# A change to a kernel

A Trainium2 kernel in Tile. Each change is traced through the code before it is run; then its result is given, and at the end why.

## The inputs

From the reference program:

~~~python
kernel_name = 'mk_gnn_ffn_d4_gnn_r8_32a928'
~~~

The reference program's inputs, by name, type and shape:

~~~text
x: float32 [256, 768]
src: int32 [4096]
dst: int32 [4096]
edge_type_3: int32 [4096]
L0_gnn_query_embs: float32 [8, 64, 768]
L0_gnn_W_rel1: float32 [3, 768, 768]
L0_gnn_W_root1: float32 [768, 768]
L0_gnn_b1: float32 [768]
L0_gnn_W_rel2: float32 [3, 768, 768]
L0_gnn_W_root2: float32 [768, 768]
L0_gnn_b2: float32 [768]
L0_gnn_Wg: float32 [768, 1536]
L0_gnn_bg: float32 [768]
L0_gnn_Wq: float32 [768, 1536]
L0_gnn_bq: float32 [768]
L0_ffn_g1: float32 [768]
L0_ffn_b1: float32 [768]
L0_ffn_g2: float32 [768]
L0_ffn_b2: float32 [768]
L0_ffn_Wr: float32 [768]
L0_ffn_br: float32 []
L0_ffn_Wq: float32 [768, 768]
L0_ffn_bq: float32 [768]
L0_ffn_Wk: float32 [768, 768]
L0_ffn_bk: float32 [768]
L0_ffn_Wv: float32 [768, 768]
L0_ffn_bv: float32 [768]
L0_ffn_Wo: float32 [768, 768]
L0_ffn_bo: float32 [768]
L0_ffn_Wm: float32 [768, 768]
L0_ffn_bm: float32 [768]
L0_ffn_W1: float32 [768, 384]
L0_ffn_bf1: float32 [384]
L0_ffn_W2: float32 [384, 768]
L0_ffn_bf2: float32 [768]
L1_gnn_W1: float32 [768, 1024]
L1_gnn_a_src1: float32 [4, 256]
L1_gnn_a_dst1: float32 [4, 256]
L1_gnn_b1: float32 [1024]
L1_gnn_g1: float32 [1024]
L1_gnn_be1: float32 [1024]
L1_gnn_Wr1: float32 [768, 1024]
L1_gnn_br1: float32 [1024]
L1_gnn_W2: float32 [1024, 768]
L1_gnn_a_src2: float32 [1, 768]
L1_gnn_a_dst2: float32 [1, 768]
L1_gnn_b2: float32 [768]
L1_gnn_g2: float32 [768]
L1_gnn_be2: float32 [768]
L1_gnn_Wr2: float32 [1024, 768]
L1_gnn_br2: float32 [768]
L1_ffn_Wr: float32 [8, 768]
L1_ffn_Wi: float32 [8, 384, 768]
L1_ffn_bi: float32 [8, 384]
L1_ffn_Wo: float32 [8, 768, 384]
L1_ffn_bo: float32 [8, 768]
L2_gnn_W1: float32 [1024, 768]
L2_gnn_att_src1: float32 [8, 128]
L2_gnn_att_dst1: float32 [8, 128]
L2_gnn_b1: float32 [1024]
L2_gnn_W2: float32 [768, 1024]
L2_gnn_att_src2: float32 [1, 768]
L2_gnn_att_dst2: float32 [1, 768]
L2_gnn_b2: float32 [768]
L2_ffn_gate_w: float32 [8, 768]
L2_ffn_gate_b: float32 [8]
L2_ffn_W1: float32 [8, 768, 768]
L2_ffn_B1: float32 [8, 768]
L2_ffn_W3: float32 [8, 768, 768]
L2_ffn_B3: float32 [8, 768]
L2_ffn_W2: float32 [8, 384, 768]
L2_ffn_B2: float32 [8, 768]
L2_ffn_Ws1: float32 [768, 768]
L2_ffn_Bs1: float32 [768]
L2_ffn_Ws3: float32 [768, 768]
L2_ffn_Bs3: float32 [768]
L2_ffn_Ws2: float32 [384, 768]
L2_ffn_Bs2: float32 [768]
L3_gnn_W: float32 [64, 64]
L3_gnn_attn_l: float32 [1, 12, 64]
L3_gnn_attn_r: float32 [1, 12, 64]
L3_gnn_W_res: float32 [64, 64]
L3_ffn_W_qkv: float32 [2304, 768]
L3_ffn_b_qkv: float32 [2304]
L3_ffn_W_gate: float32 [8, 768]
L3_ffn_b_gate: float32 [8]
L3_ffn_A: float32 [8, 16, 768]
L3_ffn_B_lora: float32 [8, 2304, 16]
L3_ffn_W_proj: float32 [768, 768]
L3_ffn_b_proj: float32 [768]
~~~

## The kernel

This version passes the check below. Parts that the changes do not touch are left out, as marked.

~~~python
from contextlib import ExitStack
import concourse.bass as bass
import concourse.tile as tile
from concourse import mybir
from concourse._compat import with_exitstack
from concourse.masks import make_identity
F32 = mybir.dt.float32
BF16 = mybir.dt.bfloat16
F16 = mybir.dt.float16
I32 = mybir.dt.int32
AF = mybir.ActivationFunctionType
OP = mybir.AluOpType
# ... lines 13 to 15 left out
P = 128
N = 256
NC = 2
D = 768
KD = D // P
NE = 4096
NREL = 3
NB, LQ = 8, 64
RING, PIECE = 8, 3 * D
# ... lines 25 to 35 left out
COL_AT = {}
# ... lines 37 to 41 left out
SMALL_AT = {}
# ... lines 43 to 47 left out
def graph_ffn_stack_kernel(ctx: ExitStack, tc: tile.TileContext, a: dict, out: bass.AP):
    nc = tc.nc
    const = ctx.enter_context(tc.tile_pool(name="const", bufs=1))
    small = ctx.enter_context(tc.tile_pool(name="small", bufs=2))
    wpool = ctx.enter_context(tc.tile_pool(name="weights", bufs=RING))
# ... lines 53 to 57 left out
    def bank(name="ps"):
        turn[0] += 1
        return one_bank(("al", "sd", "al", "qy")[turn[0] % 4], name)
# ... lines 61 to 64 left out
        return psacc.tile([P, 2, 512], F32, tag="acc", name=name)
    def st(shape, name, dtype=F32, bufs=2):
        return small.tile(shape, dtype, tag=name, name=name, bufs=bufs)
    def load_piece(pool, src, name, tag="w", bufs=None):
        kc, M = src.shape[0] // P, src.shape[1]
        t = pool.tile([P, PIECE], F32, tag=tag, name=name, bufs=bufs)[:, :kc * M].rearrange("p (c n) -> p c n", c=kc)
        nc.sync.dma_start(t, src.rearrange("(c p) n -> p c n", p=P))
        return t
# ... lines 73 to 77 left out
    pin = tc.keep_in_program_order
    def mm_t(ps, w, lo, xT, kcs, start=True, stop=True, fixed=False):
# ... lines 80 to 83 left out
    def mm_n(acc, w, xT, kcs, c, m, stop=True):
# ... lines 85 to 100 left out
    def col(name, i):
        at = COL_AT[name] + i
# ... lines 103 to 106 left out
    ident = const.tile([P, P], F32, name="ident")
# ... lines 108 to 136 left out
    def rank_mask(v, n, k, name):
# ... lines 138 to 140 left out
        own = v[:, :, :, None].to_broadcast([P, NC, n, n])
# ... lines 142 to 147 left out
        mask = st([P, NC, n], name)
        nc.vector.tensor_scalar(mask, rank, float(k), None, op0=OP.is_lt)
# ... lines 150 to 163 left out
        ps = bank("ps_router")
# ... lines 165 to 171 left out
    def attention(pool, qT, kT, v, ctxT):
# ... lines 173 to 192 left out
        def mix(hp, pr):
# ... lines 194 to 207 left out
        ahead = [weigh(0), weigh(1)]
# ... lines 209 to 218 left out
    def gat(pool, xl, H, C, a2, cnt, neg, clamp, post, by_pair, ready=None, spread=None, fill=None):
# ... lines 220 to 223 left out
        spreads, zs, rs, pts, tps, accs, due = {}, {}, {}, {}, {}, {}, []
# ... lines 225 to 268 left out
        def mix(h, d):
            if d not in accs:
                accs[d] = acc2("gat_acc")
            for lo in range(h * C, (h + w) * C, wide):
                i, at, j = lo // half, lo % half, lo // C - h
# ... lines 274 to 308 left out
    def scaled(dst, acc, r, C, H, hs, d, plus):
# ... lines 310 to 313 left out
        for h in hs:
            i, at, s = h * C // half, h * C % half, slice(h * C, (h + 1) * C)
# ... lines 316 to 327 left out
    held = ctx.enter_context(tc.tile_pool(name="keep", bufs=1, space=bass.MemoryType.DRAM))
    def bias_store(pool, name, n, w):
        at, m = COL_AT[name], w * 8 * n
        ps = bank("ps_b")
# ... lines 332 to 355 left out
    kept = held.tile([P, NC, N], F32, name="kept")
    dram = rel_ctx.enter_context(tc.tile_pool(name="dram", bufs=2, space=bass.MemoryType.DRAM))
    with tc.tile_pool(name="g0", bufs=1) as g0, tc.tile_pool(name="g0t", bufs=2) as g0t, \
            tc.tile_pool(name="g0s", bufs=3) as g0s, tc.tile_pool(name="g0w", bufs=5) as g0w:
# ... lines 360 to 364 left out
        xn = wtile("xn", (NC, D))
        hT = feature_tile("xT")
        ahead = [spread_of(x, D, c) for c in range(NC)]
# ... lines 368 to 387 left out
        pieces = [(r, c, i) for r in range(NREL) for c in range(NC) for i in range(2)]
        with tc.tile_pool(name="graph", bufs=1) as gp, tc.tile_pool(name="onehot", bufs=5) as oh:
# ... lines 390 to 401 left out
            accs = [acc2(f"cnt_acc{s}") for s in range(NC)]
            last = NE // P - 1
# ... lines 404 to 534 left out
        def blend(hT, qiT, nT, qy, c):
            cs = slice(c * P, (c + 1) * P)
            als = []
            def take():
                for i in range(2):
                    als.append(g0s.tile([P, 576], F32, tag="stg", name="al")[:, :384])
                    pin(nc.scalar.copy(als[i], al_ps[c][i]))
            first, gap = (3, 9) if c == 0 else (2, 1)
            later(1, take)
            for t in range(3):
                ks = slice(t * 2, t * 2 + 2)
                at = 256 if c == 0 or t != 1 else 0
# ... lines 547 to 561 left out
                def mix(th=th, old=old, new=new, sg=sg):
# ... lines 563 to 588 left out
        for layer in range(2):
# ... lines 590 to 593 left out
            gT = feature_tile("gT")
# ... lines 595 to 638 left out
            def total(b, f, g):
# ... lines 640 to 644 left out
            waiting, before = [], None
            for n, (b, f) in enumerate(units):
                q = qT[:, f, b * LQ:(b + 1) * LQ]
                if n % 3 == 2:
                    at = (n // 3) % 4 * LQ
# ... lines 650 to 652 left out
                if n % 3 != 2:
                    pin(nc.gpsimd.tensor_tensor(g, g, q[:, None, :].to_broadcast([P, NPB, LQ]), OP.mult))
                    waiting.append((b, f, g))
# ... lines 656 to 662 left out
                before = late[1]
# ... lines 664 to 667 left out
            hT, more = nT, []
            if layer == 0:
# ... lines 670 to 672 left out
                more = [(r, c, i) for c in range(NC) for r in range(NREL) for i in range(2)]
# ... lines 674 to 687 left out
    rows = ctx.enter_context(tc.tile_pool(name="rows", bufs=5))
    masks = ctx.enter_context(tc.tile_pool(name="masks", bufs=1))
# ... lines 690 to 692 left out
    cnt1 = masks.tile([P, NC, N], F32, name="cnt1")
# ... lines 694 to 703 left out
    with tc.tile_pool(name="f0", bufs=4) as f0, tc.tile_pool(name="f0t", bufs=5) as f0t, \
            tc.tile_pool(name="f0a", bufs=3) as f0a:
# ... lines 706 to 715 left out
        ahead = [spread_of(hs, D, c) for c in range(NC)]
# ... lines 717 to 719 left out
        before = f0a.tile([P, NC, N], F32, name="before", bufs=1)
# ... lines 721 to 724 left out
        ps = bank("ps_score")[:, :N]
# ... lines 726 to 728 left out
        at = SMALL_AT["L0_ffn_br"]
        nc.scalar.activation(sc, ps, AF.Sigmoid, bias=smalls[:, at:at + 1])
        own = f0a.tile([P, NC], F32, name="own", bufs=1)
        mask = f0a.tile([P, NC], F32, name="mask", bufs=1)
        keep = f0a.tile([P, NC], F32, name="keep", bufs=1)
        wcol = f0a.tile([P, NC], F32, name="wcol", bufs=1)
        for c in range(NC):
            t1 = f0a.tile([P, N], F32, name="t1", bufs=2)
            t2 = f0a.tile([P, N], F32, name="t2", bufs=2)
            nc.vector.tensor_tensor(t1[:, :P], sc[:, c * P:(c + 1) * P], ident, OP.mult)
            nc.vector.tensor_reduce(own[:, c:c + 1], t1[:, :P], AX.X, OP.add)
            nc.vector.tensor_scalar(t1, sc, own[:, c:c + 1], None, op0=OP.is_lt)
            nc.vector.scalar_tensor_tensor(t2, sc, own[:, c:c + 1], before[:, c, :], op0=OP.is_equal, op1=OP.mult)
            nc.vector.tensor_tensor(t1, t1, t2, OP.add)
            nc.vector.tensor_reduce(mask[:, c:c + 1], t1, AX.X, OP.add)
        top = float(max(1, int(round(0.15 * N))))
        nc.vector.tensor_scalar(keep, mask, top, None, op0=OP.is_ge)
        nc.vector.tensor_scalar(mask, mask, top, None, op0=OP.is_lt)
# ... lines 747 to 750 left out
        nc.vector.tensor_scalar(wcol, own, tot, None, op0=OP.mult)
        ps = bank("ps_pool")
# ... lines 753 to 759 left out
        for dst, wn in ((aT, "L0_ffn_Wq"), (kT, "L0_ffn_Wk")):
            w = load_w(a[wn], "w_qk")
            for o in range(KD):
                ps = bank("ps_qk")[:, :N]
                mm_t(ps, w, o * P, nT, KD)
                if dst is aT:
# ... lines 766 to 777 left out
        nc.vector.tensor_scalar(neg, cnt, 0.0, -BIG, op0=OP.is_equal, op1=OP.mult)
        nc.vector.tensor_copy(cnt1, cnt)
        for d in range(NC):
            nc.vector.tensor_tensor(cnt1[:, d, d * P:(d + 1) * P], cnt[:, d, d * P:(d + 1) * P], ident, OP.add)
        nc.vector.tensor_scalar(neg1, cnt1, 0.0, -BIG, op0=OP.is_equal, op1=OP.mult)
# ... lines 783 to 788 left out
        for c in range(NC):
# ... lines 790 to 792 left out
            nc.vector.tensor_scalar(ao[:, c, :], ao[:, c, :], mask[:, c:c + 1], None, op0=OP.mult)
# ... lines 794 to 798 left out
        accs = []
        for c in range(NC):
            accs.append(acc2("m_acc"))
            mm_n(accs[c], w, mT, KD, c, D)
        for c in range(NC):
            acc = accs[c]
# ... lines 805 to 811 left out
        for o in range(3):
            ps = bank("ps_f1")[:, :N]
# ... lines 814 to 820 left out
        xn = normed()
        for c in range(NC):
# ... lines 823 to 825 left out
            norm(x, xn, D, c)
    def plan(tiles):
        base, room, jump, more = [0] * 8, [0] * 8, [0] * 8, []
        for u, parts in enumerate(tiles):
            at = u * P
            for r, first, n in parts:
                if first == 0:
                    base[r] = at
                assert base[r] + first == at
                room[r] += n
                at += n
        for r in range(8):
            if room[r] < min(N, 2 * N // (r + 1)):
                jump[r] = (len(tiles) + len(more)) * P - room[r] - base[r]
                more.append(r)
        return base, room, jump, more
    def ranked(pool, mask):
        def tmp(shape, name, dtype=F32):
            return pool.tile(shape, dtype, name=name)
        ps = bank("ps_pos")
        for c in range(NC):
            for q in range(c + 1):
                pin(nc.tensor.matmul(ps[:, c * 8:(c + 1) * 8], upper if q == c else ones, mask[:, q, :],
                                     start=q == 0, stop=q == c))
        for q in range(NC):
            pin(nc.tensor.matmul(ps[:, 16:24], ones, mask[:, q, :], start=q == 0, stop=q == NC - 1))
        known = tmp([P, 24], "known")
        nc.vector.tensor_copy(known, ps[:, :24])
        total = known[:, 16:24]
        gt, eq = tmp([P, 8, 8], "rank_gt"), tmp([P, 8, 8], "rank_eq")
        other = total[:, None, :].to_broadcast([P, 8, 8])
        own = total[:, :, None].to_broadcast([P, 8, 8])
        nc.vector.tensor_tensor(gt, other, own, OP.is_gt)
        nc.vector.tensor_tensor(eq, other, own, OP.is_equal)
# ... lines 860 to 863 left out
        is_r = tmp([P, 8, 8], "is_r")
        nc.vector.scalar_tensor_tensor(is_r, rank[:, None, :].to_broadcast([P, 8, 8]), float(P),
                                       by_128[:, :, None].to_broadcast([P, 8, 8]), op0=OP.mult, op1=OP.is_equal)
        nc.vector.tensor_tensor(gt, is_r, by_128[:, None, :].to_broadcast([P, 8, 8]), OP.mult)
# ... lines 868 to 870 left out
        return known[:, :16].rearrange("p (c e) -> p c e", c=NC), total, is_r, who
    def dispatch(pool, plan_t, mask, before, total, is_r):
# ... lines 873 to 875 left out
        for i in range(3):
            nc.vector.tensor_tensor(q[:, i], is_r.rearrange("p r e -> p e r"),
                                    plan_t[:, i, None, :].to_broadcast([P, 8, 8]), OP.mult)
        of = tmp([P, 3, 8], "of_expert")
        nc.vector.tensor_reduce(of, q, AX.X, OP.add)
        full = tmp([P, 8], "over_e")
        nc.vector.tensor_tensor(full, total, of[:, 1], OP.is_gt)
        any_f = tmp([P, 1], "over_f")
        nc.vector.tensor_reduce(any_f, full, AX.X, OP.max)
        over = tmp([P, 1], "over", I32)
        nc.vector.tensor_copy(over, any_f)
        base, room, jump = (of[:, i, None, :].to_broadcast([P, NC, 8]) for i in range(3))
        v = tmp([P, NC, 8], "row_v")
        nc.vector.tensor_tensor(v, before, room, OP.is_ge)
        nc.vector.tensor_tensor(v, v, jump, OP.mult)
        nc.vector.tensor_tensor(v, v, base, OP.add)
        nc.vector.tensor_tensor(v, v, before, OP.add)
        lo, hi = tmp([P, NC, 8], "row_lo"), tmp([P, NC, 8], "row_hi")
        nc.vector.scalar_tensor_tensor(lo, mask, -8192.0, v, op0=OP.mult, op1=OP.add)
        nc.vector.scalar_tensor_tensor(hi, mask, 8192.0, v, op0=OP.mult, op1=OP.add)
        ends = tmp([P, NC, 2], "row_ends")
        nc.vector.tensor_reduce(ends[:, :, 0], lo, AX.X, OP.min)
        nc.vector.tensor_reduce(ends[:, :, 1], hi, AX.X, OP.max)
# ... lines 899 to 926 stand in the diff
            return rows, weights, mixT
        is_e = tmp([72, 8], "is_e", BF16)
        t = tmp([72, 8, 8], "is_e8")
        nc.vector.tensor_tensor(t, is_r[:72], sel[:, None, :].to_broadcast([72, 8, 8]), OP.mult)
        with nc.allow_low_precision("sums of one 1 and seven 0"):
            nc.vector.tensor_reduce(is_e, t, AX.X, OP.add)
        return places, is_e, over, rest
    def find(pool, places, first, n, name):
        hot = wide("hot").bitcast(BF16).rearrange("p (q m) -> p q m", q=4)[:, :, :n * P]
        for c in range(NC):
            for j in range(2):
                nc.vector.tensor_scalar(hot[:, c * 2 + j, :], count_up[:, :n * P], float(first), places[:, c, j:j + 1],
                                        op0=OP.add, op1=OP.is_equal)
        ps = bank("ps_slot")
        for u in range(n):
            for q in range(4):
                pin(nc.tensor.matmul(ps[:, u:u + 1], hot[:, q, u * P:(u + 1) * P], token[:, q // 2:q // 2 + 1],
                                     start=q == 0, stop=q == 3))
        slots = pool.tile([P, n], I32, name=name)
        nc.vector.tensor_copy(slots, ps[:, :n])
        return slots
    def down_t(acc, gT, w, c, cwT, b):
        for i in range(2):
            for k in range(3):
                pin(nc.tensor.matmul(acc[:, i, :384], gT[:, k, c * P:(c + 1) * P], w(k, i * 384, (i + 1) * 384),
# ... lines 952 to 954 left out
    def take_rows(dst, table, index):
        nc.gpsimd.indirect_dma_start(dst, None, table, bass.IndirectOffsetOnAxis(index, 0))
    def tile_t(pool, xg, name):
        t = pool.tile([P, KD, P], F32, name=name)
        for k in range(0, KD, 3):
            ps = bank("ps_xg")[:, :384].rearrange("p (k n) -> p k n", k=3)
            for j in range(3):
                pin(nc.tensor.transpose(ps[:, j, :], xg[:, (k + j) * P:(k + j + 1) * P], ident))
            nc.scalar.copy(t[:, k:k + 3, :], ps)
        return t
    def first_rows(pool, places, name):
        at = pool.tile([P, NC, P], F32, name="first_at")
        for c in range(NC):
            nc.vector.tensor_scalar(at[:, c, :], count_up[:, :P], places[:, c, 0:1], None, op0=OP.is_equal)
            nc.vector.scalar_tensor_tensor(at[:, c, :], count_up[:, :P], places[:, c, 1:2], at[:, c, :],
                                           op0=OP.is_equal, op1=OP.add)
        t = pool.tile([P, KD, P], F32, name=name)
        for k in range(0, KD, 3):
            ps = bank("ps_xg")[:, :384].rearrange("p (k n) -> p k n", k=3)
            for j in range(3):
                for c in range(NC):
                    pin(nc.tensor.matmul(ps[:, j, :], xn[:, c, (k + j) * P:(k + j + 1) * P], at[:, c, :],
                                         start=c == 0, stop=c == NC - 1))
            nc.scalar.copy(t[:, k:k + 3, :], ps)
        return t
    def by_parts(ps, parts, xT, k, ws, lo, hi, start, stop):
        at = 0
        for r, _, n in parts:
            pin(nc.tensor.matmul(ps[at:at + n, :], xT[:, k, at:at + n], ws[r](k, lo, hi), start=start, stop=stop))
            at += n
    def down_tile(gT, ws, parts, y):
        for i in range(2):
            ps = bank("ps_y")[:, :384]
            for k in range(3):
                by_parts(ps, parts, gT, k, ws, i * 384, (i + 1) * 384, k == 0, k == 2)
            nc.scalar.copy(y[:, i * 384:(i + 1) * 384], ps)
    def add_rows(gathered, ys, rows, weights):
        table = ys.rearrange("u p d -> (u p) d")
        for c in range(NC):
            for j in range(2):
# ... lines 995 to 1006 stand in the diff
    moe = ctx.enter_context(tc.tile_pool(name="moe", bufs=1))
    sel = moe.tile([72, 8], F32, name="sel")
    b13 = moe.tile([72, 2, D], BF16, name="b13_rows")
    bi = moe.tile([72, 1, 384], BF16, name="bi_rows")
    def pick(pool, is_e, parts):
        t = pool.tile([72, P], BF16, name="own")
        at = 0
        for r, _, n in parts:
            nc.vector.tensor_copy(t[:, at:at + n], is_e[:, r:r + 1].to_broadcast([72, n]))
            at += n
        return t
    def turned(pool, g):
        gT = pool.tile([P, 3, P], F32, name="g_turned")
        ps = bank("ps_g")[:, :384].rearrange("p (k n) -> p k n", k=3)
        for k in range(3):
            pin(nc.tensor.transpose(ps[:, k, :], g[:, k * P:(k + 1) * P], ident))
        nc.scalar.copy(gT, ps)
        return gT
    def finish(pool, to, gT, ws, parts):
        y = pool.tile([P, D], F32, tag="y", name="y")
        down_tile(gT, ws, parts, y)
        if to is not None:
            nc.scalar.dma_start(to, y)
        return y
    def nth(who, r):
        return nc.values_load(who[0:1, r:r + 1], [SP], min_val=0, max_val=7, **UNCHECKED)
# ... lines 1033 to 1040 stand in the diff
                    return
                loaded[key] = load()
                keys.append(key)
                at[0] += 1
        def done(*keys):
            freed.update(keys)
            pump()
        return loaded, pump, done
# ... lines 1049 to 1054 stand in the diff
    ones = moe.tile([P, P], F32, name="ones")
    count_up = moe.tile([P, 7 * P], F16, name="count_up")
    token = moe.tile([P, NC], BF16, name="token")
    by_128 = moe.tile([P, 8], F32, name="by_128")
    def constants(pool):
# ... lines 1060 to 1066 stand in the diff
                    if r == 0 or value != values[r - 1]:
                        nc.gpsimd.memset(plans[i][:, j, r:], float(value))
        nc.vector.memset(sel, 0.0)
        for g in range(3):
            r = slice(g * 32, g * 32 + 8)
            nc.vector.tensor_copy(sel[r], ident[r, g * 32:g * 32 + 8])
# ... lines 1073 to 1075 left out
        nc.vector.tensor_copy(count_up, up_i)
# ... lines 1077 to 1085 left out
    with tc.tile_pool(name="g1", bufs=1) as g1, tc.tile_pool(name="g1a", bufs=2) as g1a:
# ... lines 1087 to 1089 left out
        turn_chunk(xn, h0T, KD, 0)
        turn_chunk(xn, h0T, KD, 1)
# ... lines 1092 to 1099 left out
        for c in range(NC):
            acc = acc2("xl_acc")
            mm_n(acc, w, h0T, KD, c, hc)
            for i in range(2):
                nc.scalar.copy(xl[:, c, i * 512:(i + 1) * 512], acc[:, i, :])
# ... lines 1105 to 1109 left out
        def put(c, acc):
            nc.scalar.copy(halves(r1[:, c, :]), acc)
# ... lines 1112 to 1119 left out
        gat(g1a, xl, 4, 256, a2, cnt1, neg1, OP.add, post, False, fill=fill,
# ... lines 1121 to 1124 left out
        ahead = [spread_of(h1, hc, c) for c in range(NC)]
# ... lines 1126 to 1129 left out
        for c in range(NC):
            norm(h1, h1, hc, c, g_row, b_row, ahead[c])
            nc.vector.scalar_tensor_tensor(h1[:, c, :], h1[:, c, :], 0.0, r1[:, c, :], op0=OP.max, op1=OP.add)
        for c in range(NC):
# ... lines 1134 to 1136 left out
            nc.scalar.copy(halves(xl2[:, c, :]), acc[:, :, :384])
# ... lines 1138 to 1157 left out
        gat(g1a, xl2, 1, D, a2, cnt1, neg1, OP.add, post, False, fill=fill,
# ... lines 1159 to 1161 left out
        xn = normed()
        for c in range(NC):
            norm(x, xn, D, c)
    def add_acc(acc, c):
        nc.vector.tensor_tensor(halves(x[:, c, :]), acc[:, :, :384], halves(x[:, c, :]), OP.add)
    def weights_t(pool, cw, n, name):
        cwT = pool.tile([n, N], F32, name=name)
        nc.vector.memset(cwT, 1.0)
        ps = bank("ps_cw")
        for c in range(NC):
            nc.tensor.transpose(ps[:8, c * P:(c + 1) * P], cw[:, c, :], ident)
        nc.vector.tensor_copy(cwT[:8, :], ps[:8, :N])
        return cwT
    with tc.tile_pool(name="f1", bufs=1) as f1, tc.tile_pool(name="f1a", bufs=2) as f1a:
        table = held.tile([N, D], F32, name="table1")
        nc.gpsimd.dma_start(table.rearrange("(c p) d -> p c d", p=P), xn)
        xT = f1.tile([P, KD, N], F32, name="xT2")
        for c in range(NC):
            turn_chunk(xn, xT, KD, c)
        bo = f1.tile([8, D], F32, name="bo1")
        nc.gpsimd.dma_start(bo, a["L1_ffn_bo"])
# ... lines 1183 to 1195 stand in the diff
            return f1a.tile([P, D], F32, tag="rows", name=name, bufs=4)
        ys = results[0]
        def take(index):
            xg = gathered("xg")
            take_rows(xg, table, index)
            return xg
        def views(parts, kind):
            return {r: (lambda k, lo, hi, t=loaded[r, kind]: t[:, k, lo:hi]) for r, _, _ in parts}
        def up(xgT, parts, own):
            ps = acc2("up_acc")[:, 0, :384]
            pin(nc.tensor.matmul(ps, own, bi[:, 0, :], start=True, stop=False))
            ws = views(parts, "wi")
            for k in range(KD):
                by_parts(ps, parts, xgT, k, ws, 0, 384, False, k == KD - 1)
            g = f1a.tile([P, 384], F32, name="g1")
            nc.scalar.activation(g, ps, AF.Gelu)
            return g
        last_use = {}
        for u, parts in enumerate(TILES1):
            for r, _, _ in parts:
                last_use[r] = u
# ... lines 1217 to 1234 stand in the diff
        cwT = weights_t(f1, cw, 8, "cwT1")
        end = len(TILES1) - 1
        last = None
# ... lines 1238 to 1257 stand in the diff
            accs.append(acc2("moe_acc"))
# ... lines 1259 to 1265 stand in the diff
        xT = g2.tile([P, 8, N], F32, tag="t", name="xT3")[:, :KD, :]
        w = load_w(a["L2_gnn_W1T"], "w_g3")
        xl = g2.tile([P, NC, hc], F32, tag="l", name="xl3")
        asrc, adst, b1 = row("L2_gnn_att_src1"), row("L2_gnn_att_dst1"), row("L2_gnn_b1")
        a2 = st([P, 2, NC, 8], "gat_a8")
        for c in range(NC):
            turn_chunk(xn, xT, KD, c)
        for c in range(NC):
            acc = acc2("xl3_acc")
            mm_n(acc, w, xT, KD, c, hc)
            for i in range(2):
                nc.scalar.copy(xl[:, c, i * 512:(i + 1) * 512], acc[:, i, :])
# ... lines 1278 to 1294 left out
        for c in range(NC):
            acc = acc2("xl4_acc")
            mm_n(acc, w, h1T, 8, c, D)
            nc.scalar.copy(halves(xl2[:, c, :]), acc[:, :, :384])
            if c == 0:
                dots(g2a, a2, xl2, 0, 1, D, (asrc, adst), (0,))
        xn = normed()
        def post(d, hs, acc, rs):
            scaled(x, acc, rs, D, 1, hs, d, x[:, d, :])
            norm(x, xn, D, d)
        gat(g2a, xl2, 1, D, a2, cnt, neg, OP.add, post, False,
            ready=lambda h: dots(g2a, a2, xl2, 1, 1, D, (asrc, adst), (0,)))
    with tc.tile_pool(name="f2", bufs=1) as f2, tc.tile_pool(name="f2a", bufs=2) as f2a:
        table = held.tile([N, D], F32, name="table2")
        nc.gpsimd.dma_start(table.rearrange("(c p) d -> p c d", p=P), xn)
        xT = f2.tile([P, KD, N], F32, name="xT4")
        for c in range(NC):
            turn_chunk(xn, xT, KD, c)
        b2 = f2.tile([9, D], F32, name="b2")
        nc.gpsimd.dma_start(b2[0:8, :], a["L2_ffn_B2"])
        nc.gpsimd.dma_start(b2[8:9, :], a["L2_ffn_Bs2"].partition_broadcast(1))
        cw = router(xT, a["L2_ffn_gate_wT"])
        def up(o, w1, w3, xT, n, b1, b3, gT):
            p1, p3 = (bank(f"ps_e{i}")[:, :2 * n].rearrange("p (k n) -> p k n", k=2) for i in range(2))
# ... lines 1319 to 1321 left out
            h = f2a.tile([P, 2, 384], F32, tag="h2", name="hsw")[:, :, :n]
# ... lines 1323 to 1329 left out
            sgm = f2a.tile([P, 384], F32, tag="sgm2", name="sgm")[:, :n]
            nc.scalar.activation(sgm, h[:, 0, :], AF.Sigmoid, scale=1.702)
            nc.vector.scalar_tensor_tensor(gT[:, o, :], h[:, 1, :], 1.0, h[:, 0, :], op0=OP.add, op1=OP.mult)
            nc.vector.tensor_tensor(gT[:, o, :], gT[:, o, :], sgm, OP.mult)
        ws = [load_w(a[n], "w_s") for n in ("L2_ffn_Ws1", "L2_ffn_Ws3")]
        gs = f2.tile([P, 3, N], F32, name="gs")
        def up_shared(o):
            up(o, *ws, xT, N, lambda i: col("L2_ffn_Bs1", i), lambda i: col("L2_ffn_Bs3", i), gs)
        softmax8(cw)
        normalize8(cw)
        at = SMALL_AT["L2_ffn_gate_b"]
        s8 = st([P, NC, 8], "s8")
        nc.vector.tensor_tensor(s8, cw, smalls[:, None, at:at + 8].to_broadcast([P, NC, 8]), OP.add)
        sg = st([P, NC, 4], "sg")
        nc.vector.tensor_reduce(sg, s8.rearrange("p c (g j) -> p c g j", g=4), AX.X, OP.add)
        gm = rank_mask(sg, 4, 2, "mask4")
        gneg = st([P, NC, 4], "gneg")
        nc.vector.tensor_scalar(gneg, gm, 1.0, BIG, op0=OP.subtract, op1=OP.mult)
        s4 = s8.rearrange("p c (g j) -> p (c g) j", g=4)
        for t, op in ((gm, OP.mult), (gneg, OP.add)):
            nc.vector.tensor_tensor(s4, s4, t.rearrange("p c g -> p (c g)")[:, :, None].to_broadcast([P, NC * 4, 2]), op)
# ... lines 1351 to 1361 stand in the diff
            if kind == "2":
                return load_piece(f2a, src, "w_down", "down", DOWN)
            h = int(kind[1])
            src = src[h * 384:(h + 1) * 384, :]
            if ring is not None:
                return load_piece(f2a, src, "w_down", "down", DOWN)
            return load_piece(wpool, src, "w_e")
        DOWN, pieces = 3, []
        for parts in TILES2:
            for kind in ("10", "11", "30", "31", "2"):
                for r, first, _ in parts:
# ... lines 1373 to 1380 stand in the diff
        ys = results[1]
        def take(index):
            xg = gathered("xg")
            take_rows(xg, table, index)
            return xg
        last_use = {}
        for u, parts in enumerate(TILES2):
            for r, _, _ in parts:
                last_use[r] = u
        def free(u, kind):
            done(*[(r, kind) for r, _, _ in TILES2[u] if last_use[r] == u])
        def views(parts, kind):
            if kind == "2":
                return {r: (lambda k, lo, hi, t=loaded[r, kind]: t[:, k, lo:hi]) for r, _, _ in parts}
            return {r: (lambda k, lo, hi, r=r: loaded[r, f"{kind}{k // 3}"][:, k % 3, lo:hi]) for r, _, _ in parts}
        def up_tile(acc, xgT, parts, n, own, ks, u=None):
# ... lines 1397 to 1399 left out
            ws = views(parts, "13"[n])
            for k in ks:
                for i in range(2):
                    by_parts(acc[:, i, :384], parts, xgT, k, ws, i * 384, (i + 1) * 384, False, k == KD - 1)
                if k % 3 == 2 and u is not None:
                    free(u, f"{'13'[n]}{k // 3}")
        def gated(acc, h):
            nc.vector.tensor_tensor(h, acc[:, :, :384], h, OP.mult)
            nc.vector.tensor_scalar(h[:, 0, :], h[:, 0, :], 7.0, None, op0=OP.min)
            sgm = f2a.tile([P, 384], F32, tag="sgm2", name="sgm2")
            nc.scalar.activation(sgm, h[:, 0, :], AF.Sigmoid, scale=1.702)
            nc.vector.tensor_scalar(h[:, 1, :], h[:, 1, :], 7.0, -7.0, op0=OP.min, op1=OP.max)
            nc.vector.scalar_tensor_tensor(h[:, 1, :], h[:, 1, :], 1.0, h[:, 0, :], op0=OP.add, op1=OP.mult)
            nc.vector.tensor_tensor(sgm, h[:, 1, :], sgm, OP.mult)
            return sgm
        def first_factor(acc):
            h = f2a.tile([P, 2, 384], F32, tag="h2", name="h2")
# ... lines 1417 to 1422 stand in the diff
            for j, r in enumerate(more):
                parts = [(r, 0, P)]
                index[r] = nth(who, r)
                own = pick(f2a, is_e, parts)
                xgT = tile_t(f2a, take(slots[:, j:j + 1]), "xgT")
                for n in range(2):
                    acc = acc2("more_acc")
                    for h in range(2):
                        loaded[r, f"{'13'[n]}{h}"] = load(r, f"{'13'[n]}{h}", f2a)
                        up_tile(acc, xgT, parts, n, own, range(h * 3, h * 3 + 3))
                    if n == 0:
                        h2 = first_factor(acc)
                loaded[r, "2"] = load(r, "2")
# ... lines 1436 to 1455 stand in the diff
            if last is not None:
                gT = turned(f2a, last)
            if u < end:
                xgT = tile_t(f2a, xg, "xgT")
            acc = acc2("up3_acc")
            up_tile(acc, now, parts, 1, own, range(3), u)
            if last is not None:
                finish(f2a, ys[u - 1], gT, views(TILES2[u - 1], "2"), TILES2[u - 1])
                free(u - 1, "2")
            up_tile(acc, now, parts, 1, own, range(3, 6), u)
            last = gated(acc, h)
        add_rows(gathered, ys, rows2, w2s)
        ws2 = views([("s", 0, P)], "2")["s"]
        accs = []
        for c in range(NC):
            accs.append(acc2("moe2_acc"))
# ... lines 1472 to 1478 stand in the diff
        for i, n in enumerate(("L3_gnn_WT", "L3_gnn_WresT")):
            for j in range(2):
                nc.scalar.dma_start(bd[j * 64:(j + 1) * 64, i, j * 64:(j + 1) * 64], a[n])
        own = g3.tile([P, KD, 2, 2], F32, name="own3")
        nc.vector.memset(own, 0.0)
# ... lines 1484 to 1492 left out
        for c in range(NC):
            turn_chunk(xn, xT, KD, c)
        a2 = st([P, 2, NC, 12], "gat_a12")
        ps = bank("ps_a2")
# ... lines 1497 to 1505 left out
        pieces = [(i, c) for i in range(2) for c in range(NC)]
        def piece():
            i, c = pieces.pop(0)
# ... lines 1509 to 1512 left out
            pin(nc.scalar.copy(halves((ft, res)[i][:, c, :]), acc[:, :, :384]))
        def spread(h, w, ps):
# ... lines 1515 to 1517 left out
            for _ in range(2 if pieces else 0):
# ... lines 1519 to 1527 left out
        gat(g3a, ft, 12, 64, a2, cnt, neg, OP.max, post, True, spread=spread)
        xn = last_xn
    with tc.tile_pool(name="f3", bufs=1) as f3, tc.tile_pool(name="f3a", bufs=3) as f3a:
        xT = f3.tile([P, KD, N], F32, name="xT6")
        for c in range(NC):
            turn_chunk(xn, xT, KD, c)
# ... lines 1534 to 1536 left out
        cw = router(xT, a["L3_ffn_W_gateT"])
        at = SMALL_AT["L3_ffn_b_gate"]
        nc.vector.tensor_tensor(cw, cw, smalls[:, None, at:at + 8].to_broadcast([P, NC, 8]), OP.add)
        softmax8(cw)
        normalize8(cw)
        mask = rank_mask(cw, 8, 2, "mask8")
        nc.vector.scalar_tensor_tensor(cw.rearrange("p c e -> p (c e)"), cw.rearrange("p c e -> p (c e)"), 2.0,
                                       mask.rearrange("p c e -> p (c e)"), op0=OP.mult, op1=OP.mult)
        ad = f3.tile([P, NC, P], F32, name="ad")
        ps = bank("ps_ad").rearrange("p (c n) -> p c n", c=4)
# ... lines 1547 to 1549 left out
        for c in range(NC):
            nc.vector.tensor_tensor(ad[:, c, :].rearrange("p (e r) -> p e r", e=8),
                                    ps[:, c, :].rearrange("p (e r) -> p e r", e=8),
                                    cw[:, c, :, None].to_broadcast([P, 8, 16]), OP.mult)
        adT = f3.tile([P, N], F32, name="adT")
        ps = bank("ps_adT")[:, :N]
        for c in range(NC):
            nc.tensor.transpose(ps[:, c * P:(c + 1) * P], ad[:, c, :], ident)
        nc.scalar.copy(adT, ps)
        aT = f3.tile([P, KD, N], F32, name="aT6")
        kT = f3.tile([P, KD, N], F32, name="kT6")
        for i, dst in enumerate((aT, kT)):
            w = load_w(a["L3_ffn_W_qkvT"][:, i * D:(i + 1) * D], "w_qk3")
            for o in range(KD):
                ps = bank("ps_qk3")[:, :N]
# ... lines 1565 to 1593 left out
def _laid_out(inputs):
    import numpy as np
    i = {k: np.asarray(v) for k, v in inputs.items()}
    def split(w, axis):
        return np.concatenate([np.take(w, range(0, w.shape[axis], 2), axis), np.take(w, range(1, w.shape[axis], 2), axis)], axis)
    a = {}
    for n in ("x", "src", "dst", "edge_type_3", "L0_gnn_W_rel1", "L0_gnn_W_root1", "L0_gnn_W_rel2", "L0_gnn_W_root2",
# ... lines 1601 to 1604 left out
              "L2_ffn_W2", "L2_ffn_B2", "L2_ffn_Ws2", "L2_ffn_Bs2", "L3_ffn_b_proj"):
# ... lines 1606 to 1614 left out
    a["L1_ffn_WiT"] = i["L1_ffn_Wi"].transpose(0, 2, 1)
    a["L1_ffn_WoT"] = i["L1_ffn_Wo"].transpose(0, 2, 1)
# ... lines 1617 to 1630 left out
    as_col = dict(i)
# ... lines 1632 to 1637 left out
def kernel(**inputs):
# ... lines 1639 to 1642 left out
    for name, v in _laid_out(inputs).items():
        arrays[f"in_{name}"] = v
        args[name] = nc.dram_tensor(f"in_{name}", v.shape, mybir.dt.from_np(v.dtype), kind="ExternalInput").ap()
    out = nc.dram_tensor("out_0", (N, D), F32, kind="ExternalOutput").ap()
# ... lines 1647 to 1650 left out
~~~

## The check

Each version is built for the chip and then run in the instruction-level simulator with its race detector on. The run must end, and the outputs must be finite and agree with the reference within bounds. A version can fail by a data race, a semaphore race, a deadlock, NaN or inf, wrong values, a read of memory that it has not written, or a refusal by the build. The simulator fills memory that was never written with NaN and refuses most reads of bytes that still belong to an earlier tile. Tile gives a tile its slot at its first write; tiles of one tag take their slots in the order in which the code first writes them, while other ready work may be reordered; a deadlock over slots is found when the kernel is built.

## Change 1, to the kernel above

~~~diff
--- before.py
+++ after.py
@@ -899,28 +899,29 @@
         places = tmp([P, NC, 2], "places")
         nc.vector.tensor_scalar(places[:, :, 0], ends[:, :, 0], 8192.0, None, op0=OP.add)
         nc.vector.tensor_scalar(places[:, :, 1], ends[:, :, 1], -8192.0, None, op0=OP.add)
-        def rest(cw, last):
+        def rest(cw, first, n):
             weights = tmp([P, NC, 2], "row_w")
             for i, t in enumerate((lo, hi)):
                 nc.vector.tensor_tensor(t, t, ends[:, :, i, None].to_broadcast([P, NC, 8]), OP.is_equal)
                 nc.vector.tensor_tensor(t, t, cw, OP.mult)
                 nc.vector.tensor_reduce(weights[:, :, i], t, AX.X, OP.add)
             rel = tmp([P, NC, 2], "row_rel")
-            nc.vector.tensor_scalar(rel, places, float(last * P), None, op0=OP.subtract)
+            nc.vector.tensor_scalar(rel, places, float(first * P), None, op0=OP.subtract)
             mix = neg1.rearrange("p c (j n) -> p c j n", j=2)
-            for c in range(NC):
-                for j in range(2):
-                    nc.vector.tensor_scalar(mix[:, c, j, :], count_up[:, :P], rel[:, c, j:j + 1], weights[:, c, j:j + 1],
-                                            op0=OP.is_equal, op1=OP.mult)
-            nc.vector.tensor_tensor(mix[:, :, 0, :], mix[:, :, 0, :], mix[:, :, 1, :], OP.add)
-            ps = bank("ps_mix")[:, :N]
-            for c in range(NC):
-                nc.tensor.transpose(ps[:, c * P:(c + 1) * P], mix[:, c, 0, :], ident)
-            mixT = cnt1[:, 0, :]
-            nc.scalar.copy(mixT, ps)
+            mixT = [cnt1[:, u, :] for u in range(n)]
+            for u in range(n):
+                for c in range(NC):
+                    for j in range(2):
+                        nc.vector.tensor_scalar(mix[:, c, j, :], count_up[:, u * P:(u + 1) * P], rel[:, c, j:j + 1],
+                                                weights[:, c, j:j + 1], op0=OP.is_equal, op1=OP.mult)
+                nc.vector.tensor_tensor(mix[:, :, 0, :], mix[:, :, 0, :], mix[:, :, 1, :], OP.add)
+                ps = bank("ps_mix")[:, :N]
+                for c in range(NC):
+                    nc.tensor.transpose(ps[:, c * P:(c + 1) * P], mix[:, c, 0, :], ident)
+                nc.scalar.copy(mixT[u], ps)
             kept = tmp([P, NC, 2], "row_kept")
             nc.vector.tensor_scalar(kept, rel, 0.0, None, op0=OP.is_lt)
-            nc.vector.scalar_tensor_tensor(kept, rel, float(P), kept, op0=OP.is_ge, op1=OP.add)
+            nc.vector.scalar_tensor_tensor(kept, rel, float(n * P), kept, op0=OP.is_ge, op1=OP.add)
             nc.vector.tensor_tensor(weights, weights, kept, OP.mult)
             rows = tmp([P, NC, 2], "rows", I32)
             nc.vector.tensor_tensor(rows, places, kept, OP.mult)
@@ -995,12 +996,14 @@
                 y = gathered("yg")
                 take_rows(y, table, rows[:, c, j:j + 1])
                 nc.vector.scalar_tensor_tensor(x[:, c, :], y, weights[:, c, j:j + 1], x[:, c, :], op0=OP.mult, op1=OP.add)
+    def mix_in(acc, y, mixT, c, stop=False):
+        for i in range(2):
+            pin(nc.tensor.matmul(acc[:, i, :384], mixT[:, c * P:(c + 1) * P], y[:, i * 384:(i + 1) * 384],
+                                 start=False, stop=stop))
     def end_tiles(accs, y, mixT):
         xn = normed()
         for c in range(NC):
-            for i in range(2):
-                pin(nc.tensor.matmul(accs[c][:, i, :384], mixT[:, c * P:(c + 1) * P], y[:, i * 384:(i + 1) * 384],
-                                     start=False, stop=True))
+            mix_in(accs[c], y, mixT, c, True)
             add_acc(accs[c], c)
             norm(x, xn, D, c)
         return xn
@@ -1033,8 +1036,8 @@
     def stream(pieces, held_by_others):
         loaded, freed, rings, at = {}, set(), {"w": [None] * (RING - len(held_by_others)) + held_by_others}, [0]
         freed.add(None)
-        def pump():
-            while at[0] < len(pieces):
+        def pump(upto=None):
+            while at[0] < len(pieces if upto is None else pieces[:upto]):
                 key, ring, bufs, load = pieces[at[0]]
                 keys = rings.setdefault(ring, [])
                 if len(keys) >= bufs and keys[len(keys) - bufs] not in freed:
@@ -1049,6 +1052,7 @@
     TILES1 = [[(0, 0, 128)], [(0, 128, 64), (7, 0, 64)], *[[(r, 0, 128)] for r in range(1, 5)], [(5, 0, 64), (6, 0, 64)]]
     TILES2 = [[(0, 0, 128)], [(0, 128, 64), (7, 0, 64)], [(1, 0, 128)], [(3, 0, 64), (4, 0, 64)], [(2, 0, 128)],
               [(5, 0, 64), (6, 0, 64)]]
+    MIXED = (2, 1)
     plans = [moe.tile([P, 3, 8], F32, name=f"plan{i}") for i in range(2)]
     results = [held.tile([len(t) + len(plan(t)[3]), P, D], F32, name=f"ys{i}") for i, t in enumerate((TILES1, TILES2))]
     upper = moe.tile([P, P], F32, name="upper")
@@ -1060,7 +1064,7 @@
         zero = pool.tile([P, D], F32, name="zero")
         nc.gpsimd.memset(zero, 0.0)
         for i, tiles in enumerate((TILES1, TILES2)):
-            more = results[i][len(tiles) - 1:]
+            more = results[i][len(tiles) - MIXED[i]:]
             nc.gpsimd.dma_start(more.rearrange("u p d -> p u d"), zero[:, None, :].to_broadcast([P, more.shape[0], D]))
             for j, values in enumerate(plan(tiles)[:3]):
                 for r, value in enumerate(values):
@@ -1183,13 +1187,14 @@
         cw = router(xT, a["L1_ffn_WrT"])
         mask = rank_mask(cw, 8, 2, "mask8")
         before, total, is_r, who = ranked(f1, mask)
-        def load(r, kind):
+        def load(r, kind, pool=wpool, *ring):
             if kind == "wi":
                 index[r] = nth(who, r)
-            return load_piece(wpool, a["L1_ffn_WiT" if kind == "wi" else "L1_ffn_WoT"][index[r]], kind)
+            return load_piece(pool, a["L1_ffn_WiT" if kind == "wi" else "L1_ffn_WoT"][index[r]], kind, *ring)
         index = {}
         loaded, pump, done = stream([((r, kind), "w", RING, lambda r=r, kind=kind: load(r, kind)) for parts in TILES1
                                      for kind in ("wi", "wo") for r, first, _ in parts if first == 0], [])
+        pump(4)
         places, is_e, over, rest = dispatch(f1, plans[0], mask, before, total, is_r)
         more = plan(TILES1)[3]
         def gathered(name):
@@ -1217,18 +1222,18 @@
         def free(u, kind):
             done(*[(r, kind) for r, _, _ in TILES1[u] if last_use[r] == u])
         xgT = first_rows(f1, places, "first_xgT")
+        slots1 = find(f1, places, P, len(TILES1) - 1, "slots1")
         count = nc.values_load(over[0:1, 0:1], min_val=0, max_val=1, **UNCHECKED)
         with tc.If(count > 0, preferred_fallthrough_block=False):
             slots = find(f1, places, len(TILES1) * P, len(more), "slots1_more")
             for j, r in enumerate(more):
                 parts = [(r, 0, P)]
                 for kind in ("wi", "wo"):
-                    loaded[r, kind] = load(r, kind)
+                    loaded[r, kind] = load(r, kind, f1a, "more", 2)
                 g = up(tile_t(f1a, take(slots[:, j:j + 1]), "xgT"), parts, pick(f1a, is_e, parts))
                 finish(f1a, ys[len(TILES1) + j], turned(f1a, g), views(parts, "wo"), parts)
             index.clear()
         pump()
-        slots = find(f1, places, P, len(TILES1) - 1, "slots1")
         softmax8(cw)
         nc.vector.tensor_tensor(cw, cw, mask, OP.mult)
         normalize8(cw)
@@ -1238,20 +1243,21 @@
         for u, parts in enumerate(TILES1):
             now = xgT
             if u < end:
-                xg = take(slots[:, u:u + 1])
+                xg = take(slots1[:, u:u + 1])
             if u == 0:
-                rows1, w1s, mixT = rest(cw, end)
+                rows1, w1s, mixT = rest(cw, end - 1, 2)
             g = up(now, parts, pick(f1a, is_e, parts))
             free(u, "wi")
+            if u == end:
+                add_rows(gathered, ys, rows1, w1s)
             if last is not None:
                 gT = turned(f1a, last)
             if u < end:
                 xgT = tile_t(f1a, xg, "xgT")
             if last is not None:
-                finish(f1a, ys[u - 1], gT, views(TILES1[u - 1], "wo"), TILES1[u - 1])
+                y = finish(f1a, ys[u - 1] if u < end else None, gT, views(TILES1[u - 1], "wo"), TILES1[u - 1])
                 free(u - 1, "wo")
             last = g
-        add_rows(gathered, ys, rows1, w1s)
         gT = turned(f1a, last)
         accs = []
         for c in range(NC):
@@ -1259,7 +1265,9 @@
             for i in range(2):
                 pin(nc.tensor.matmul(accs[c][:, i, :384], cwT[:, c * P:(c + 1) * P], bo[:, i * 384:(i + 1) * 384],
                                      start=True, stop=False))
-        xn = end_tiles(accs, finish(f1a, None, gT, views(parts, "wo"), parts), mixT)
+        for c in range(NC):
+            mix_in(accs[c], y, mixT[0], c)
+        xn = end_tiles(accs, finish(f1a, None, gT, views(parts, "wo"), parts), mixT[1])
     with tc.tile_pool(name="g2", bufs=1) as g2, tc.tile_pool(name="g2a", bufs=2) as g2a:
         hc = 1024
         split = bias_load(g2, b13, stored["L2_ffn_B1"], 6, 2)
@@ -1351,11 +1359,10 @@
         mask = rank_mask(s8, 8, 2, "mask8")
         up_shared(0)
         before, total, is_r, who = ranked(f2, mask)
-        places, is_e, over, rest = dispatch(f2, plans[1], mask, before, total, is_r)
         index = {}
         def load(r, kind, ring=None):
             if r == "s":
-                return load_piece(f2a, a["L2_ffn_Ws2"], "w_down", "down", DOWN)
+                return load_piece(wpool, a["L2_ffn_Ws2"], "w_s2")
             if r not in index:
                 index[r] = nth(who, r)
             src = a[f"L2_ffn_W{kind[0]}"][index[r]]
@@ -1373,8 +1380,10 @@
                     if first == 0:
                         pieces.append(((r, kind), *(("d", DOWN) if kind == "2" else ("w", RING)),
                                        lambda r=r, kind=kind: load(r, kind)))
-        pieces.append((("s", "2"), "d", DOWN, lambda: load("s", "2")))
+        pieces.append((("s", "2"), "w", RING, lambda: load("s", "2")))
         loaded, pump, done = stream(pieces, ["s0", "s1", "s2", "s3"])
+        pump(4)
+        places, is_e, over, rest = dispatch(f2, plans[1], mask, before, total, is_r)
         more = plan(TILES2)[3]
         def gathered(name):
             return f2a.tile([P, D], F32, tag="rows", name=name, bufs=4)
@@ -1417,6 +1426,7 @@
             nc.scalar.copy(h, acc[:, :, :384])
             return h
         up_shared(1)
+        slots2 = find(f2, places, 0, len(TILES2), "slots2")
         count = nc.values_load(over[0:1, 0:1], min_val=0, max_val=1, **UNCHECKED)
         with tc.If(count > 0, preferred_fallthrough_block=False):
             slots = find(f2, places, len(TILES2) * P, len(more), "slots2_more")
@@ -1436,20 +1446,19 @@
                 finish(f2a, ys[len(TILES2) + j], turned(f2a, gated(acc, h2)), views(parts, "2"), parts)
             index.clear()
         pump()
-        slots = find(f2, places, 0, len(TILES2), "slots2")
-        xg = take(slots[:, 0:1])
+        xg = take(slots2[:, 0:1])
         nc.vector.tensor_tensor(cw, cw, mask, OP.mult)
         up_shared(2)
         done("s0", "s1", "s2", "s3")
         end = len(TILES2) - 1
-        rows2, w2s, mixT = rest(cw, end)
+        rows2, w2s, mixT = rest(cw, end, 1)
         cwT = weights_t(f2, cw, 9, "cwT2")
         xgT = tile_t(f2a, xg, "xgT")
         last = None
         for u, parts in enumerate(TILES2):
             own, now = pick(f2a, is_e, parts), xgT
             if u < end:
-                xg = take(slots[:, u + 1:u + 2])
+                xg = take(slots2[:, u + 1:u + 2])
             acc = acc2("up1_acc")
             up_tile(acc, now, parts, 0, own, range(6), u)
             h = first_factor(acc)
@@ -1472,7 +1481,7 @@
             down_t(accs[c], gs, ws2, c, cwT, b2)
             if c == 0:
                 gT = turned(f2a, last)
-        xn = end_tiles(accs, finish(f2a, None, gT, views(parts, "2"), parts), mixT)
+        xn = end_tiles(accs, finish(f2a, None, gT, views(parts, "2"), parts), mixT[0])
     with tc.tile_pool(name="g3", bufs=1) as g3, tc.tile_pool(name="g3a", bufs=2) as g3a:
         bd = g3.tile([P, 2, P], F32, name="bd")
         nc.vector.memset(bd, 0.0)
~~~

### Trace

1. The diff, hunk by hunk.
 - `rest` takes `(first, n)`. It builds `n` transposed mix tiles in `cnt1[:, u, :]`, reuses `mix` (in `neg1`) per `u`, and widens `kept` to `n * P`.
 - `mix_in` is split out of `end_tiles`.
 - `pump` gains `upto`.
 - `MIXED = (2, 1)` sets how many tiles are mixed on chip and where the zero fill of `results[i]` starts.
 - L1 load takes a pool and ring arguments. `pump(4)` runs before `dispatch`.
 - In L1, `find` for `slots1` moves ahead of the `If`. Inside the `If`, loads go to `f1a`, tag `"more"`, two buffers.
 - In the L1 loop, `add_rows` moves into trip `u == end`, the last `ys` store is dropped, and `y` is kept for `mix_in`.
 - L2: the `"s"` piece moves to the `w` ring, `pump(4)` comes before `dispatch`, `slots2` is found before the `If`, and `rest(cw, end, 1)` is called.

2. `rest` in L1. `TILES1` has 1 + 1 + 4 + 1 = 7 tiles, so `end` = 6 and the call is `rest(cw, 5, 2)`. `rel` is `places - 640`. For `u` = 0 the compare uses `count_up[:, 0:128]`, for `u` = 1 `count_up[:, 128:256]`; the tile is 896 wide. `cnt1` is `[P, NC, N]`, so `cnt1[:, 1, :]` exists and matches `ps` of 256 columns. Can trip 1 overwrite `mix` before the transposes of trip 0 read it? Both name the same tile, and Tile orders the write after the read. Later printed `gat` calls take `cnt, neg`, so `cnt1` is free here.

3. Row coverage in L1. `kept` is 1 for `rel < 0` (tiles 0..4) and for `rel >= 256` (overflow). For tiles 5 and 6 it is 0, so the gather takes row 0 with weight 0. `results[0][5:]` is zero-filled; `finish` stores `ys[0]`..`ys[4]` on trips 1..5 and passes `None` on trip 6. `add_rows` on trip 6 is traced after the store of `ys[4]`. Coverage is complete.

4. The kept `y`. Tag `y` has two buffers in `f1a` (the pool's default). At trip 6 `y` holds tile 5; the later `finish(f1a, None, ...)` takes the other slot, whose store of `ys[4]` precedes. The two `mix_in` calls on `y` come before it in the text. The accumulators start with the `cwT` matmul (`start=True`), continue with `mix_in(..., stop=False)`, and end in `end_tiles` with `stop=True`. The chain is whole in each bank, half `i` sitting in its own 512-float bank.

5. `pump(4)` in L1. The pieces run per tile, kind `wi` then `wo`, for parts with `first == 0`. Tile 0 gives `(0,wi)`, `(0,wo)`; tile 1 gives `(7,wi)`, `(7,wo)`, because part `(0, 128, 64)` has `first` 128. So four `wpool` tiles are loaded, `loaded[0,"wi"]`, `loaded[0,"wo"]`, `loaded[7,"wi"]` and `loaded[7,"wo"]` name them, and `at[0]` = 4. `who` comes from `ranked`, which runs before, so the index is available.

6. The `If` body. For each `r` in `more`: `loaded[r, kind] = load(r, kind, f1a, "more", 2)`. Does `more` hold a rank that was already loaded? `plan(TILES1)` appends `r` where `room[r] < min(256, 512 // (r + 1))`.
 - r0: 192 < 256, yes.
 - r1: 128 < 256, yes.
 - r2: 128 < 170, yes.
 - r3: 128 < 128, no; r4: 128 < 102, no.
 - r5: 64 < 85, yes; r6: 64 < 73, yes.
 - r7: 64 < 64, no.
 So `more` = [0, 1, 2, 5, 6], and the trace of the body rebinds `loaded[0,"wi"]` and `loaded[0,"wo"]` to the `f1a` tiles.

7. Is the entry restored? After the body come `index.clear()` and `pump()`. In the old text `pump()` started at `at[0]` = 0 and stored `loaded[key] = load()` for rank 0 afresh, which undid the rebinding. Now it starts at 4, with `(1,wi)`. Ranks 1, 2, 5 and 6 are reloaded as their pieces come up; rank 0 never is. `views` binds `t=loaded[r, kind]` when called, and `up(now, parts, ...)` for `u` = 0 calls it after the `If`. Tiles 0 and 1, both with a rank-0 part, therefore read the `f1a` `"more"` tiles instead of the prefetched ones. No printed line puts the old entries back.

8. Slots of tag `"more"`. There are two buffers and 5 × 2 = 10 tiles: `(0,wi)` and `(0,wo)` take the two slots, and `(1,wi)` needs one of them to be freed. A tile's release follows all its accessors. The accessors of `(0,wi)` include the `by_parts` matmuls of `up` in trips 0 and 1, outside the `If`; those of `(0,wo)` include `finish` in trips 1 and 2. The third tile is first written inside the `If`, which is scheduled as one unit, and the later matmuls cannot enter it. So `(1,wi)` waits for a slot that frees only after instructions following the `If`, and the `If` cannot end until `(1,wi)` has loaded. That is a cycle over slots, met by the build whatever the value of `count`.

9. L2 for the same pattern. `pieces[:4]` is `(0,"10")`, `(0,"11")`, `(0,"30")`, `(0,"31")`. Rank 0 has room 192 < 256, so it is in `more`, and `loaded[r, f"{'13'[n]}{h}"] = load(..., f2a)` rebinds these four to tag `"down"` with three buffers. `pump()` resumes past them, so the loop over `TILES2` reads the conditional tiles. The fourth `"down"` tile would need one of the three slots held by `(0,"10")`, `(0,"11")` and `(0,"30")`, all read again after the `If`: the same cycle.

10. Remaining places. The `w` ring in L2 starts as four `None` plus `s0`..`s3`; four early pieces meet `None` at `keys[0..3]`, all in `freed`, so `pump(4)` is not stopped early. The `"s"` piece is last in the `w` order, and its read `views([("s", 0, P)], "2")` still finds key `("s", "2")`. `slots1` and `slots2` have the same widths, 6 each, as before and need only `places`, which `dispatch` has made. The 18,432 bytes per partition added to `f1a` cannot be summed from the printed lines.

11. Weighing. Mixing, rows and accumulators close. The certain fault is the rebinding of `loaded[0, ...]` with no reload: its extra readers after the `If` hold the two `"more"` slots that the `If` itself needs again. It is met at build. Were the slots somehow granted, an untaken branch would leave the rank-0 weights unwritten, a memory read fault, but that comes later. The forecast is a deadlock over slots.

Verdict before the run: it deadlocks (chance of passing: 4 in 100).

### Result

The version deadlocked.

~~~text
DeadlockException: Deadlock detected!
Tile wi_4566 (needed by I-4567, InstDMACopy from kernel.py::71) is waiting for a slot of tag 'more' of pool 'f1a' (bufs=2); all of that tag's slots are held by wi_4514, wo_4516.
Tile own_4741 (needed by I-4742, InstTensorCopy from kernel.py::1018) is waiting for a slot of tag 'own' (without tag= or offset=, a tile's tag is its name) of pool 'f1a' (bufs=2); all of that tag's slots are held by own_4637, own_4689.
If the tiles on a line above must be live at the same time, raise bufs= for their tag or give some of them another tag.
  line 1656, in kernel: with tile.TileContext(nc) as tc:
~~~

## Trying a fix

Steps 7 and 8 found this: `wi_4514` and `wo_4516` are rank 0's `more` tiles, and `wi_4566` is rank 1's. The `own` line, rank 6 behind ranks 2 and 5, is the same stall further on. Step 9's L2 twin needs the same cure: restore the prefetched entries after each body.

~~~diff
--- before.py
+++ after.py
@@ -1224,4 +1224,5 @@
         xgT = first_rows(f1, places, "first_xgT")
         slots1 = find(f1, places, P, len(TILES1) - 1, "slots1")
+        prefetched = dict(loaded)
         count = nc.values_load(over[0:1, 0:1], min_val=0, max_val=1, **UNCHECKED)
         with tc.If(count > 0, preferred_fallthrough_block=False):
@@ -1234,4 +1235,5 @@
                 finish(f1a, ys[len(TILES1) + j], turned(f1a, g), views(parts, "wo"), parts)
             index.clear()
+        loaded.update(prefetched)
         pump()
         softmax8(cw)
@@ -1428,4 +1430,5 @@
         up_shared(1)
         slots2 = find(f2, places, 0, len(TILES2), "slots2")
+        prefetched = dict(loaded)
         count = nc.values_load(over[0:1, 0:1], min_val=0, max_val=1, **UNCHECKED)
         with tc.If(count > 0, preferred_fallthrough_block=False):
@@ -1446,4 +1449,5 @@
                 finish(f2a, ys[len(TILES2) + j], turned(f2a, gated(acc, h2)), views(parts, "2"), parts)
             index.clear()
+        loaded.update(prefetched)
         pump()
         xg = take(slots2[:, 0:1])
~~~

The four prefetched entries of each layer are bound again before `pump()` and `views`, so no reader after an `If` names a tile of its body. Each `more` pair is then released within its own trip, and the `down` tiles likewise. No tile is added by the patch. What remains open is the space for the 18,432 bytes of tag `more`, and slot orders that rest on left-out lines. The mixing and row coverage recount correctly, so a pass is likely. Chance of passing: 86 in 100.

The patched version passed the check.

The run confirms that the patched version builds and passes; it was not run on a chip. The patch cures the fault for the check and adds no wait: it gives up no overlap and no part of the change. The L2 pair was not tested alone, so it is not proven. The pass also settles the room for tag `more`. The ranks given to the `own` tiles are read from the spacing of their numbers, which is likely but not shown.

## Why change 1 failed

The deciding rule is Tile's: a slot is freed only after all its tile's accessors, and an `If` block is scheduled as one unit, so no slot that the block needs again may have a reader after it.

Before the change, `pump()` started from 0 after the `If` and stored rank 0 again, which hid the rebinding.

On a chip. The build stops while the instructions are being ordered, so no program exists and nothing reaches a chip.

The trace in hindsight. Steps 6 to 8 decided it: rank 0 in `more`, rebound names, and two slots with readers after the `If`. The message confirms them.

Step 10 is false in "need only `places`": `find` also reads `count_up` and `token`; the outcome is unaffected. Step 1 is false in that `MIXED` "sets how many tiles are mixed on chip": in the printed code it sets only where the zero fill starts, and the number of mixed tiles is the literal passed to `rest`. The two agree, so the outcome is unaffected here too.

Step 9's L2 cycle is sound by the code, but was not run as a separate fault; the patched version lacks it through the second `prefetched`. Step 11's unwritten rank 0 weights, not run, are likewise absent there, since `loaded.update(prefetched)` restores the early tiles. The result settles that the build meets the cycle first.

To carry over. When a prefetch is moved ahead of a conditional block that stores into the same dictionary of tiles, check which names the block rebinds and whether a later load or an explicit rebinding replaces them before code after the block reads them.
